# A change to a kernel

A Trainium2 kernel in raw Bass. Each change is traced through the code before it is run; then its result is given, and at the end why.

## The inputs

From the reference program:

~~~python
kernel_name = 'mk_adaln_d1_jaxref_r4_8db7de'
~~~

The reference program's inputs, by name, type and shape:

~~~text
L0_attn_in_features: float32 [8, 512, 256]
L0_attn_q_proj_weight: float32 [256, 256]
L0_attn_k_proj_weight: float32 [256, 256]
L0_attn_v_proj_weight: float32 [256, 256]
L0_attn_o_proj_weight: float32 [256, 256]
L0_ffn_ln_g: float32 [256]
L0_ffn_ln_b: float32 [256]
L0_ffn_wq: float32 [256, 256]
L0_ffn_wk: float32 [256, 256]
L0_ffn_wv: float32 [256, 256]
L0_ffn_wo: float32 [256, 256]
L0_ffn_gate_w: float32 [8, 256]
L0_ffn_w1: float32 [8, 256, 1024]
L0_ffn_b1: float32 [8, 1024]
L0_ffn_w2: float32 [8, 1024, 256]
L0_ffn_b2: float32 [8, 256]
L0_c: float32 [8, 256]
L0_wmod: float32 [256, 1536]
~~~

## The kernel

This version passes the check below. Parts that the changes do not touch are left out, as marked.

~~~python
import itertools
from contextlib import ExitStack
import numpy as np
import concourse.bass as bass
from concourse import mybir
F32 = mybir.dt.float32
BF16 = mybir.dt.bfloat16
I32 = mybir.dt.int32
ALU = mybir.AluOpType
ACT = mybir.ActivationFunctionType
AX_X = mybir.AxisListType.X
P = 128
LN_EPS = 1e-5
GATE_MIN = 0.25
NEWTON = 3
GUESS_STEPS = 3
ROOT_STEPS = GUESS_STEPS + 1 + 4 * NEWTON
MASKED = -1e30
LEAD = 8
FIRST_LEAD = 7
HEADS = (16, 32)
WIDTH = (16, 8)
CAUSAL = (True, False)
M_PARTS = 3
SLICES = 8
FIRST_SLICES = ((0, 4, 6), (0, 3, 5))
Q_COPIES = ((0, 3, False), (0, 2, False), (0, 1, False))
K_COPIES = ((0, 3, True), (1, 2, True), (2, 1, True))
BLANK_SLICES = ((3, 7), (6, 7))
TILES = 2
# ... lines 31 to 37 stand in the diff
LOOPS = BATCHES - 2
UNITS = ((0, 1), (2, 3, 4, 5))
T_STEPS = 4
VALUES_SLOT = (3, 1)
ROWS_AFTER = 2
NORMALISE_AFTER = 3
TURN_SLOT = 1
NEWTON_PIECE = 3 + GUESS_STEPS
LN_PIECES = NEWTON_PIECE + 3
def head_at(k):
    return k // 2 + k % 2 * (GROUP // 2)
def tile_rows(k):
    first = head_at(k) * TILES // GROUP * TILE_ROWS
    return slice(first, first + TILE_ROWS)
def column_of(a, g, i, k):
    per = GROUP // TILES
    return (g % (UNIT_HEADS // GROUP) * PASSES[a] + i) * per + head_at(k) % per
PIECES = {"ffn_sum": 2, "expert_in": 2, "expert_out": 4}
SLOTS = GROUP
def in_pieces(*item):
    return [(*item, part) for part in range(PIECES[item[0]])]
def one_each(steps):
    return [(step,) for step in steps]
def attention(main, lead, beside, handed=(), hand_on=None, rows_after=(ROWS_AFTER, ROWS_AFTER), sooner={}):
    out, waiting = [], {}
    for at, item in handed:
        waiting.setdefault(at, []).append(item)
    def later(at, item):
        at = sooner.get(item, at)
        if at is not None:
            waiting.setdefault(at, []).append(item)
    count = max(len(main), len(lead))
    early = set()
    for p in range(count):
        steps = lead[p] if p < len(lead) else ()
        for h, half in enumerate((range(2), range(2, SLOTS))):
            if p < len(main):
                for k in half:
# ... lines 76 to 81 left out
            ready = [item for k in half for item in waiting.pop((p, k), [])]
# ... lines 83 to 94 left out
        if p < len(main):
# ... lines 96 to 100 left out
            if s % T_STEPS == T_STEPS - 1:
                half = p * 2 + 2 + VALUES_SLOT[a] // 2 + 1
# ... lines 103 to 107 left out
    for p, k in sorted(waiting):
        if hand_on is None:
            out += waiting[p, k]
        else:
            hand_on += [((p - count, k), i) for i in waiting[p, k]]
# ... lines 113 to 118 left out
def place(plan, at, items, every=1):
    for n, item in enumerate(items):
        plan.setdefault(at + n * every, []).append(item)
def place_at(plan, ats, items):
    for at, item in zip(ats, items, strict=True):
# ... lines 124 to 126 left out
def layernorm_items(off, n):
    return [("layernorm", off, n, piece) for piece in range(LN_PIECES)]
def place_norm(plan, ats, off, n):
    place_at(plan, ats, layernorm_items(off, n))
def features_items(off, n):
    return [("to_features", off, n, c) for c in range(2)]
def v_items(a, off):
    return [("v", off, a, t) for t in range(T_STEPS)]
def qk_items(a, off):
    return [("qk", off, a, t, oc, half) for t in range(2) for oc in range(2) for half in range(2)]
def out_items(off):
    return [("attention_out", off, t) for t in range(T_STEPS)]
def place_experts(plan, off, at):
    place(plan, at, [("head_features", off, 1, 0), ("head_features", off, 1, 1)], SLOTS)
    place_at(plan, (at + 2 * SLOTS, at + 3 * SLOTS), [("ffn_sum", off, 0), ("ffn_sum", off, 1)])
    place(plan, at + 3 * SLOTS, [("keep_x", off + 1)])
    for j, start in ((0, at + 4 * SLOTS), (1, at + 8 * SLOTS)):
# ... lines 144 to 156 left out
def sections():
    norm = layernorm_items(0, 0)
    start = [("load_x", 0), *norm[:NEWTON_PIECE + 1]]
    norm_1, qk_0 = layernorm_items(1, 0), qk_items(0, 0)
    scale = [*norm[NEWTON_PIECE + 1:]]
    first = [("load_x", 1), *features_items(0, 0)]
    for n, item in enumerate(qk_0):
# ... lines 164 to 171 stand in the diff
    place_at(beside, (18, 22, 26), qk_items(0, 1)[:3])
    main = steps_of_attention(0, 0) + steps_of_attention(1, 0)
    ahead = one_each(main)
    early, handed = [], []
    before += attention([], ahead[:FIRST_LEAD], beside, hand_on=early, sooner={("max_rows", 0, 0, 0): (4, 1)})
# ... lines 177 to 196 stand in the diff
    beside = {}
    place_at(beside, (1, 3, 5, 7), v_items(1, 0))
    place_at(beside, (9, 11), features_items(0, 1))
# ... lines 200 to 207 stand in the diff
    place(beside, 0, [("load_x", 2), ("load_expert_in", 0, 0), ("load_expert_out", 0, 0), ("stacks", 0, 4)])
    place(beside, 7, [("bias_part", 0, 0), ("bias_columns", 0)])
    place_at(beside, (11, 13), [("head_features", 1, 0, 0), ("head_features", 1, 0, 1)])
    place_norm(beside, (8, 10, 12, 14, 14, 14, 15, 24, 25), 2, 0)
    place_at(beside, (15, 17, 19, 23), out_items(1))
    place(beside, 28, [("load_residual", 2)])
# ... lines 214 to 216 left out
    place(beside, 35, [("stacks", 0, 5)])
    place_norm(beside, (34, 36, 38, 40, 41, 42, 42, 52, 54), 1, 1)
    place_at(beside, (55, 60, 60), [("ffn_input", 1, 0), ("ffn_input", 1, 1), ("load_mod", 2)])
    place_at(beside, (77, 81), features_items(1, 1))
    place_norm(beside, (70, 72, 74, 76, 76, 77, 77, 86, 87), 1, 2)
    place(beside, 75, [("stacks", 2, 0)])
    place_at(beside, (91, 93), features_items(1, 2))
    place_at(beside, (95, 97, 99, 103), v_items(1, 1))
    place(beside, 103, [("stacks", 2, 1)])
    place_at(beside, range(107, 139, 4), qk_items(1, 1))
    place(beside, n1 + 7, [("keep_v", 1)])
    place(beside, n1 + 18, [("stacks", 1, 2)])
    place(beside, n1 + 36, [("stacks", 1, 3)])
    place_experts(beside, 0, n1 + 15)
    place(beside, n1 + 64, [("load_gate", 1)])
    ahead = steps_of_attention(0, 1)[LEAD:] + steps_of_attention(2, 0) + steps_of_attention(1, 1)[:LEAD]
    left = []
    loop = attention(steps_of_attention(0, 1) + steps_of_attention(2, 0), one_each(ahead), beside, handed, left)
    assert handed == turn_on(left)
    beside = {}
    place(beside, 0, [("stacks", 0, 4), ("load_expert_in", 0, 0), ("load_expert_out", 0, 0)])
    place(beside, 7, [("bias_part", 0, 0), ("bias_columns", 0)])
# ... lines 239 to 241 left out
    place(beside, 34, [("ffn_input", 1, 0), ("ffn_input", 1, 1)])
    place_norm(beside, (43, 44, 45, 46, 46, 46, 46, 50, 51), 1, 2)
    place(beside, 35, [("stacks", 0, 5)])
# ... lines 245 to 248 left out
    for u, at in zip(UNITS[1], (88, 103, 135, 167), strict=True):
# ... lines 250 to 255 left out
    ahead = steps_of_attention(0, 1)[LEAD:] + steps_of_attention(1, 1)
    after = attention(steps_of_attention(0, 1) + steps_of_attention(1, 1), one_each(ahead), beside, handed)
    after = [item for item in after if item != ("keep_x", 2)]
# ... lines 259 to 304 left out
def build(nc, x, wq1, wk1, wv1, wo1, ln_g, ln_b, wq2, wk2, wv2, wo2, w1, b1, w2, b2, c, wmod, out):
    _, S, D = x.shape
    E, _, F = w1.shape
    T = S // P
    C = D // P
    FT = F // P
# ... lines 311 to 314 left out
    q_dram = [nc.dram_tensor("q_parts0", (2, SLICES, D, S), BF16, kind="Internal").ap(),
              nc.dram_tensor("q_parts1", (2, C, SLICES, P, S), BF16, kind="Internal").ap()]
    k_dram = [nc.dram_tensor("k_parts0", (2, SLICES, D, S), BF16, kind="Internal").ap(),
              nc.dram_tensor("k_parts1", (2, C, SLICES, P, S), BF16, kind="Internal").ap()]
    mod_dram = nc.dram_tensor("mod_rows", (BATCHES, 4 * D), F32, kind="Internal").ap()
    with ExitStack() as ctx:
# ... lines 321 to 324 left out
        def sem(name):
            return ctx.enter_context(nc.semaphore(name))
# ... lines 327 to 331 left out
        q_stack = [sb("q_stack%d" % n, [P, UNIT_HEADS, S], BF16) for n in range(3)]
        k_stack = [sb("k_stack%d" % n, [P, UNIT_HEADS, S], BF16) for n in range(3)]
        probs = [sb("probs%d" % n, [P, GROUP, S]) for n in range(2)]
        v_tile = [sb("v_tile%d" % a, [P, T, HEADS[a], WIDTH[a] + 1]) for a in range(2)]
        w_qkv = [[sb("w%s%d" % (n, a), [P, C, D]) for n in "qkv"] for a in range(2)]
        w_o = [sb("wo%d" % a, [P, C, D]) for a in range(2)]
        w_in = sb("w_in", [P, C, F])
        w_out = sb("w_out", [P, FT, D])
        v_next = sb("v_next", [P, T, HEADS[1], WIDTH[1]])
# ... lines 341 to 346 left out
        ffn_xT_next = sb("ffn_xT_next", [P, C, S])
        ffn_xT = sb("ffn_xT", [P, C, S])
        act_T = sb("act_T", [P, C, S])
        parts = [sb("parts%s" % n, [P, 3, C, S], BF16) for n in "qk"]
        rest = sb("rest", [P, 2, S])
# ... lines 352 to 355 left out
        out_raw = sb("out_raw", [P, 2, S])
        inv_sum = sb("inv_sum", [P, T * GROUP])
        heads = sb("heads", [P, T, D])
        heads_T = sb("heads_T", [P, C, S])
        expert_xT = sb("expert_xT", [P, C, S])
        hidden_T = sb("hidden_T", [P, FT, EXP_TOK])
        y_out = sb("y_out", [P, 2, 2, D])
# ... lines 363 to 367 left out
        b1_T = sb("b1_T", [P, E * FT])
        b1_cur = sb("b1_cur", [P, 2, FT])
# ... lines 370 to 372 left out
        mean_var = sb("mean_var", [P, 3, T, 2])
        rstd = sb("rstd", [P, 3, T])
        root = sb("root", [P, 3, 2, T])
# ... lines 376 to 382 stand in the diff
        def stage(tile, at, shape):
            n = shape[0] * shape[1]
            flat_tile = tile[:, :, :].rearrange("p a s -> p (a s)")[:, at:at + n]
            return flat_tile.rearrange("p (c d) -> p c d", c=shape[0])
        stage_w = [stage(w_in, C * D * i, (C, D)) for i in range(4)]
        stage_w2 = [stage(w_out, C * D * i, (C, D)) for i in range(2)]
        stage_b1 = stage(w_out, 2 * C * D, (1, P))[:, 0, :]
# ... lines 390 to 397 left out
        ffn_weights_in = sem("ffn_weights_in")
# ... lines 399 to 406 left out
        mod_rows_made = sem("mod_rows_made")
        mod_cols_made = sem("mod_cols_made")
# ... lines 409 to 415 stand in the diff
        residual_loaded = sem("residual_loaded")
        v_kept = sem("v_kept")
# ... lines 418 to 422 left out
        rstd_made = [sem("rstd_made%d" % n) for n in range(3)]
# ... lines 424 to 428 left out
        stack_loaded = [sem("stack_loaded%d" % u) for u in range(6)]
# ... lines 430 to 444 left out
        main_names = ("before", "loop", "after")
        def number(fill):
            return fill[1]
        def wait(eng, semaphore, value):
            if value > 0:
                eng.wait_ge(semaphore, value)
        def filled_by(name, item):
            return fills[name, item] if (name, item) in fills else fills[name, (*item, 0)]
        def walk(eng, share, names, in_pieces=False):
            for name, items in plan:
                if name not in names:
                    continue
                if not in_pieces:
                    items = [i[:-1] if i[0] in PIECES else i for i in items
                             if i[0] not in PIECES or i[-1] == PIECES[i[0]] - 1]
                for turn in range(LOOPS if name == "loop" else 1):
                    for item in items:
                        if item[0] in share:
                            fs = [(bank, turn * per_loop[bank] + n) for bank, n in filled_by(name, item)]
                            share[item[0]](item[1] + turn + (LOOPS if name == "after" else 0), fs, *item[2:])
# ... lines 465 to 468 left out
        def buffer_of(u, b):
            if (b == 0 and u < 2 or b == BATCHES - 1 and u >= 2):
                return (u + 1) % 3
            return u % 3
        def buffer_free(u, b):
            per = 2 * T
            one, all_one = values_done[1], steps_of[1]
            if u < 2:
                if b < 2:
                    return values_done[0], per * b * u
                return one, all_one * (b - 2) + per * (u + 2)
            if b == BATCHES - 1:
                return one, all_one * (b - 1) + per * u if u < 5 else all_one * b + per
            if u == 2:
                return (values_done[0], 2 * per) if b == 0 else (one, all_one * b)
            if u == 5:
                return one, all_one * b + per
            return values_done[0], 2 * per * (b + 1) + per * (u - 2)
        def unit_of(a, h):
            return UNITS[a][h // UNIT_HEADS]
        stack_dmas = [4 + 4, 4 + 4, 2 + 2, 2 + 2, 2 + 2, 2 + 2]
        copies = 4 * len(Q_COPIES)
        steps_of = [T * h // GROUP for h in HEADS]
        def load_stack(eng, b, u, dram, stack, rows):
            a = 0 if u in UNITS[0] else 1
            at = u % 2 * UNIT_HEADS
            per = GROUP // TILES
            columns = UNIT_HEADS // TILES * PASSES[a]
            src = dram[0][b % 2] if a == 0 else dram[1][b % 2, (u - 2) // 2]
            src = src.rearrange("i (d h) s -> (i d) h s", d=WIDTH[a])[:, at:at + UNIT_HEADS, :]
            src = src.rearrange("(i r) (g t k) s -> t i r g (k s)", r=TILE_ROWS, t=TILES, k=per)
            for t in range(TILES):
                dst = stack[buffer_of(u, b)][t * TILE_ROWS:(t + 1) * TILE_ROWS, 0:columns, :]
# ... lines 502 to 507 stand in the diff
        block = ctx.enter_context(nc.Block())
        @block.sync
        def _(sp):
# ... lines 511 to 519 left out
            def load_mod(b, f):
# ... lines 521 to 525 left out
            def load_gate(b, f):
                wait(sp, y_made, 2 * b + 1)
                sp.dma_start(gb_bc[:, :], mod_dram[b, 3 * D:4 * D].partition_broadcast(P)).then_inc(gate_loaded, 16)
                for j in range(2):
                    sp.dma_start(b2_bc[:, j, :], b2[(b * 2 + j) % E].partition_broadcast(P)).then_inc(gate_loaded, 16)
# ... lines 531 to 533 left out
            def load_expert_in(b, f, j):
                e = (b * 2 + j) % E
                if b == 0 and j == 0:
                    sp.wait_ge(pro_drained, 9)
                    sp.wait_ge(perm_done, 4)
# ... lines 539 to 544 left out
            def load_expert_out(b, f, j):
                e = (b * 2 + j) % E
                if b == 0 and j == 0:
                    sp.wait_ge(pro_drained, 9)
                    sp.wait_ge(perm_done, 4)
                wait(sp, y_made, 2 * b + j + 1)
                sp.dma_start(w_out[:, :, :], w2[e].rearrange("(f p) n -> p f n", p=P)).then_inc(w_out_loaded, 16)
            def qk(b, f, a, t, oc, half):
                if half == 0:
                    return
                wait(sp, split_made[a], 8 * b + 2 * (2 * t + oc) + 2)
                dram = (q_dram, k_dram)[t][a][b % 2]
                dst = dram[:, oc * P:(oc + 1) * P, :] if a == 0 else dram[oc]
                dst = dst.rearrange("i p s -> p i s")
                for at, (part, n, again) in zip(FIRST_SLICES[a], (Q_COPIES, K_COPIES)[t], strict=True):
                    src = parts[t][:, part:part + 1, oc, :].broadcast_to([P, n, S]) if again else parts[t][:, part:part + n, oc, :]
                    sp.dma_start(dst[:, at:at + n, :], src).then_inc(parts_stored[a], 16)
            def stacks(b, f, u):
                a = 0 if u in UNITS[0] else 1
# ... lines 564 to 570 stand in the diff
            def max_rows(b, f, a, g):
                groups = HEADS[a] // GROUP
                u = unit_of(a, g * GROUP)
                per, at = GROUP // TILES, column_of(a, g, PASSES[a] - 1, 0)
                wait(sp, max_split[a], 4 * groups * b + 4 * g + 4)
                for m in range(M_PARTS):
                    dst = q_stack[buffer_of(u, b)][MAX_ROW + m:P:TILE_ROWS, at:at + per, :]
                    sp.dma_start(dst.rearrange("p h (q t) -> p (h q) t", t=P), max_parts[:, g % 2, m, :]).then_inc(max_stored[a][g % 2], 16)
            def expert_out(b, f, j, k):
                if k == 0:
                    return
                wait(sp, y_made, 2 * b + j + 2)
                half = out[b].rearrange("(j t p) d -> j p t d", j=2, p=P)[j]
                sp.dma_start(half, y_out[:, j, :, :]).then_inc(y_stored[j], 16)
# ... lines 585 to 606 stand in the diff
                      "load_expert_in": load_expert_in, "load_expert_out": load_expert_out, "qk": qk,
                      "stacks": stacks, "max_rows": max_rows, "expert_in": expert_in, "expert_out": expert_out}, main_names)
            for j in range(2):
                sp.wait_ge(y_stored[j], 16 * BATCHES + 1)
        @block.gpsimd
        def _(pool):
# ... lines 613 to 615 left out
            for a in range(2):
                pool.memset(v_tile[a][:, :, :, WIDTH[a]:WIDTH[a] + 1], 1.0).then_inc(const_made, 1)
            pool.wait_ge(const_made, 5)
            pool.affine_select(out=ident[:, :], in_=ident[:, :], compare_op=ALU.not_equal, fill=1.0, base=0,
# ... lines 620 to 627 stand in the diff
                cols = slice(half * (S // 2), (half + 1) * (S // 2))
                bank, _ = f[0]
                wait(pool, drained[bank], number(f[0]) + 1)
                if t == 0 and oc == 0:
                    other, count = previous(a, b)
                    wait(pool, parts_stored[other], 16 * copies * count)
                pool.tensor_copy(parts[t][:, 1, oc, cols], rest[:, buf, cols]).then_inc(second_made[a], 1)
                wait(pool, second_made[a], n + 1)
                pool.tensor_tensor(parts[t][:, 2, oc, cols], rest[:, buf, cols], parts[t][:, 1, oc, cols], ALU.subtract)\
                    .then_inc(split_made[a], 1)
            def max_rows(b, f, a, g):
# ... lines 639 to 642 left out
                per = [48 * (h // GROUP // 2) for h in HEADS]
                if g >= 2:
                    wait(pool, max_stored[a][buf], per[a] * b + 48 * (g // 2))
                else:
                    other, count = previous(a, b)
                    wait(pool, max_stored[other][buf], per[other] * count)
# ... lines 649 to 666 left out
            def ffn_input(b, f, half):
                for t in range(2 * half, 2 * half + 2):
                    wait(pool, normed_made[1], T * (b - 1) + t + 1)
                    pool.tensor_tensor(ffn_x[:, t, :], normed[1][:, t, :], mod_bc[:, 1, :], ALU.mult).then_inc(ffn_scaled, 1)
                for t in range(2 * half, 2 * half + 2):
                    wait(pool, ffn_scaled, T * b + t + 1)
                    pool.tensor_tensor(ffn_x[:, t, :], ffn_x[:, t, :], mod_bc[:, 2, :], ALU.add).then_inc(ffn_x_made, 1)
            def attention_out(b, f, t):
# ... lines 675 to 677 left out
                pool.tensor_tensor(x1[:, t, :], x1[:, t, :], x_again[:, t, :], ALU.add).then_inc(x1_made, 1)
            def expert_out(b, f, j, k):
# ... lines 680 to 684 left out
                pool.tensor_tensor(y_out[:, j, :, :], y_out[:, j, :, :], x_res[:, 2 * j:2 * j + 2, :], ALU.add)\
                    .then_inc(y_made, 1)
            def bias_part(b, f, piece):
                wait(pool, gate_loaded, 48 * (b + 1))
                for j in range(2):
                    pool.tensor_tensor(b2_bc[:, j, :], b2_bc[:, j, :], gb_bc[:, :], ALU.mult).then_inc(bias_gated, 1)
                wait(pool, x1_made, T * (b + 1))
                for j in range(2):
                    wait(pool, bias_gated, 2 * b + j + 1)
# ... lines 694 to 717 stand in the diff
        def _(act):
            with nc.allow_non_contiguous_dma("a few kilobytes"):
                for cc in range(C):
# ... lines 721 to 723 left out
            act.wait_ge(small_in, 16 * C)
            nc.scalar.activation(silu[:, 0, :, :], c_T[:, :, :], ACT.Exp, scale=-1.0).then_inc(silu_exp, 1)
            act.dma_start(stage_w[2], wv1.rearrange("(c p) n -> p c n", p=P)).then_inc(weights_in, 16)
# ... lines 727 to 735 stand in the diff
                a = 0 if u in UNITS[0] else 1
# ... lines 737 to 745 stand in the diff
            def qk(b, f, a, t, oc, half):
                (bank, n), = f
                wait(act, filled[bank], number(f[0]) + 1)
                if t == 0 and oc == 0 and half == 0:
                    other, count = previous(a, b)
                    wait(act, parts_stored[other], 16 * copies * count)
                cols = slice(half * (S // 2), (half + 1) * (S // 2))
                nc.scalar.activation(parts[t][:, 0, oc, cols], region[bank][:, 0:S // 2], ACT.Copy).then_inc(top_made[a], 1)
            last_v = {}
            def v(b, f, a, t):
# ... lines 756 to 758 left out
                d = WIDTH[a]
                dst = v_tile[0][:, t, :, 0:d] if a == 0 and b != 1 else next_values(a)[:, t, :, :]
                nc.scalar.activation(dst, region[bank][:, 0:D].rearrange("p (h d) -> p h d", d=d), ACT.Copy)\
                    .then_inc(drained[bank], 1)
            def to_features(b, f, n, cc):
# ... lines 764 to 775 left out
            def scores(b, f, a, s, k):
# ... lines 777 to 785 left out
                nc.scalar.activation(probs[s % 2][:, head_at(k), q0:S], region[bank][:, q0:S], ACT.Exp,
                                     scale=float(WIDTH[a]) ** -0.5).then_inc(drained[bank], 1)
# ... lines 788 to 818 left out
            def bias_columns(b, f):
                for j in range(2):
                    e = (b * 2 + j) % E
                    nc.scalar.activation(b1_cur[:, j, :], b1_T[:, e * FT:(e + 1) * FT], ACT.Copy).then_inc(b1_made, 1)
            def first_v(b, f):
                wait(act, values_done[0], steps_of[0] * b)
                wait(act, drained["side"], number(last_v[0]) + 1)
                nc.scalar.activation(v_tile[0][:, :, :, 0:WIDTH[0]], next_values(0), ACT.Copy).then_inc(first_v_kept, 1)
            def keep_v(b, f):
                wait(act, values_done[1], steps_of[1] * b)
                nc.scalar.activation(v_tile[1][:, :, :, 0:WIDTH[1]], v_next[:, :, :, :], ACT.Copy).then_inc(v_kept, 1)
# ... lines 830 to 845 left out
        def _(pe):
# ... lines 847 to 866 left out
            def to_features(b, f, n, cc):
                (bank, _), = f
                start_fill(f[0])
                if n == 1:
                    wait(pe, ffn_x_made, T * (b + 1))
                    src = ffn_x
                else:
                    wait(pe, normed_made[n], T * (b + 1))
                    src = normed[n % 2]
                for t in range(T):
                    ins = pe.transpose(region[bank][:, t * P:(t + 1) * P], src[:, t, cc * P:(cc + 1) * P], ident[:, :])
# ... lines 878 to 883 left out
            def to_features_noted(b, f, n, cc):
                to_features(b, f, n, cc)
                features_fill[n, cc] = f[0]
            def qk(b, f, a, t, oc, half):
                (bank, _), = f
                if t == 0 and oc == 0 and half == 0:
                    wait_drained([features_fill[2 * a, c2] for c2 in range(C)], bank)
                start_fill(f[0])
                if b == 0 and a == 1:
                    wait(pe, perm_done, 4)
                cols = slice(half * (S // 2), (half + 1) * (S // 2))
                for cc in range(C):
                    ins = pe.matmul(region[bank][:, 0:S // 2], w_qkv[a][t][:, cc, oc * P:(oc + 1) * P], act_T[:, cc, cols],
                                    start=(cc == 0), stop=(cc == C - 1))
                ins.then_inc(filled[bank], 1)
            def v(b, f, a, t):
# ... lines 900 to 903 left out
                for cc in range(C):
                    ins = pe.matmul(region[bank][:, 0:D], act_T[:, cc, t * P:(t + 1) * P], w_qkv[a][2][:, cc, :],
                                    start=(cc == 0), stop=(cc == C - 1))
                ins.then_inc(filled[bank], 1)
            maxima_fill, pair_bank = {}, {}
            def maxima(b, f, a, s, k):
# ... lines 910 to 916 stand in the diff
                start_fill(f[0])
                maxima_fill[g] = f[0]
                if k % 2 == 0:
                    pair_bank["max"] = bank
                    return
                for i in range(PASSES[a]):
                    for kk, to in ((k - 1, pair_bank["max"]), (k, bank)):
                        rows, at = tile_rows(kk), column_of(a, g, i, kk)
                        last = i == PASSES[a] - 1
                        ins = pe.matmul(region[to][:, 0:keys], q_stack[buf][rows, at, qt * P:(qt + 1) * P],
                                        k_stack[buf][rows, at, 0:keys], start=(i == 0), stop=last)
# ... lines 928 to 934 left out
            def scores(b, f, a, s, k):
                g, kt = s // T, s % T
                u = unit_of(a, g * GROUP)
                buf = buffer_of(u, b)
# ... lines 939 to 948 left out
                for i in range(PASSES[a]):
                    for kk, to in ((k - 1, pair_bank["scores"]), (k, bank)):
                        rows, at = tile_rows(kk), column_of(a, g, i, kk)
                        last = i == PASSES[a] - 1
                        ins = pe.matmul(region[to][:, q0:S], k_stack[buf][rows, at, kt * P:(kt + 1) * P],
# ... lines 954 to 1007 left out
            def ffn_sum(b, f, mc, cc):
# ... lines 1009 to 1012 left out
                ins = pe.matmul(region[bank], w_o[1][:, cc, mc * P:(mc + 1) * P], heads_T[:, cc, :],
# ... lines 1014 to 1035 left out
            def expert_out(b, f, j, k, part):
                (bank, _), = f
                if part == 0:
# ... lines 1039 to 1042 left out
                for ft in range(2 * part, 2 * part + 2):
                    ins = pe.matmul(region[bank][:, 0:D], hidden_T[:, ft, k * P:(k + 1) * P],
                                    w_out[:, ft, :], start=(ft == 0), stop=(ft == FT - 1))
                if part == 3:
                    ins.then_inc(filled[bank], 1)
            walk(pe, {"to_features": to_features_noted, "qk": qk}, ("first",), in_pieces=True)
# ... lines 1049 to 1055 stand in the diff
                       (region["max1"][0:BATCHES, 0:D], 512, 768), (region["max1"][0:BATCHES, D:2 * D], 1280, 1536))
            for dst, lo, hi in rows_at:
                st, o = (stage_mod, 0) if hi <= 768 else (stage_mod2, 768)
                for cc in range(C):
                    ins = pe.matmul(dst, silu[:, 0, cc, :], st[:, cc, lo - o:hi - o], start=(cc == 0), stop=(cc == C - 1))
# ... lines 1061 to 1065 left out
            walk(pe, {"v": v}, ("second",), in_pieces=True)
            pe.wait_ge(pro_drained, 9)
            pe.wait_ge(mod_rows_made, 4)
            walk(pe, {"to_features": to_features_noted, "qk": qk, "v": v, "maxima": maxima,
# ... lines 1070 to 1073 left out
        def _(dve):
            v = nc.vector
            def first_guess(b, n, part):
                a, y, t = root[:, n, 0, :], rstd[:, n, :], root[:, n, 1, :]
                if part:
                    wait(dve, rstd_made[n], ROOT_STEPS * b + part)
                if part == 0:
                    ins = v.tensor_scalar(a, mean_var[:, n, :, 1], LN_EPS, None, ALU.add)
                elif part == 1:
                    ins = v.tensor_scalar(t.bitcast(I32), a.bitcast(I32), 1, None, ALU.logical_shift_right)
                else:
                    ins = v.tensor_scalar(y.bitcast(I32), t.bitcast(I32), -1.0, float(0x5F3759DF), ALU.mult, ALU.add)
                ins.then_inc(rstd_made[n], 1)
            def scale_and_modulate(half):
                for t in range(2 * half, 2 * half + 2):
                    v.scalar_tensor_tensor(out=ffn_x[:, t, :], in0=x1[:, t, :], scalar=mean_var[:, 1, t, 0:1],
                                           in1=mod_bc[:, 1, :], op0=ALU.subtract, op1=ALU.mult).then_inc(ffn_scaled, 1)
                for t in range(2 * half, 2 * half + 2):
                    wait(dve, ffn_scaled, t + 1)
                    v.scalar_tensor_tensor(out=ffn_x[:, t, :], in0=ffn_x[:, t, :], scalar=rstd[:, 1, t:t + 1],
                                           in1=mod_bc[:, 2, :], op0=ALU.mult, op1=ALU.add).then_inc(ffn_x_made, 1)
            def layernorm(b, f, n, piece):
                src = (x_in, x1, ffn_x)[n]
                if n == 0 and piece == 0:
                    wait(dve, x_loaded, 16 * (b + 1))
                elif n == 1 and piece < 2:
                    wait(dve, x1_made, T * b + 2 * piece + 2)
                elif n == 2 and piece < 2:
                    wait(dve, ffn_x_made, T * b + 2 * piece + 2)
                if piece < 2:
                    for t in range(2 * piece, 2 * piece + 2):
                        v.bn_stats(stats[:, n, t, :], src[:, t, :]).then_inc(stats_made[n], 1)
                elif piece == 2:
                    for t in range(T):
                        wait(dve, stats_made[n], T * b + t + 1)
                        v.bn_aggr(mean_var[:, n, t, :], stats[:, n, t, :]).then_inc(moments_made[n], 1)
                elif piece < 3 + GUESS_STEPS:
# ... lines 1111 to 1117 stand in the diff
                    dst = normed[n % 2]
                    if n == 1 and b == 0:
                        scale_and_modulate(half)
                        return
# ... lines 1122 to 1127 stand in the diff
                (bank, _), = f
                if cc == 0:
                    v.tensor_copy(mod_cur[:, :], mod_T[:, :, b:b + 1].rearrange("p k b -> p (k b)"))\
# ... lines 1131 to 1134 left out
                v.tensor_scalar(act_T[:, cc, :], region[bank], mod_cur[:, C + cc:C + cc + 1], mod_cur[:, cc:cc + 1],
                                ALU.mult, ALU.add).then_inc(drained[bank], 1)
            def qk(b, f, a, t, oc, half):
                (bank, _), = f
                n = 2 * (2 * t + oc) + half
# ... lines 1140 to 1145 left out
                cols = slice(half * (S // 2), (half + 1) * (S // 2))
                v.tensor_tensor(rest[:, oc % 2, cols], region[bank][:, 0:S // 2], parts[t][:, 0, oc, cols], ALU.subtract)\
                    .then_inc(drained[bank], 1)
            def maxima(b, f, a, s, k):
                g, qt = s // T, s % T
                bank, _ = f[0]
                wait(dve, filled[bank], number(f[0]) + 1)
                at = head_at(k) * T + qt
                dst = neg_max[:, g % 2, at:at + 1]
                if CAUSAL[a]:
                    keys = (qt + 1) * P
                    v.tensor_tensor_reduce(region[bank][:, 0:keys], region[bank][:, 0:keys], causal[:, S - keys:S],
                                           1.0, -3e38, ALU.add, ALU.max, dst).then_inc(drained[bank], 1)
                else:
                    v.tensor_reduce(dst, region[bank], AX_X, ALU.max).then_inc(drained[bank], 1)
            def max_rows(b, f, a, g):
# ... lines 1162 to 1168 left out
                v.tensor_scalar(max_row[:, g % 2, :], side[0:GROUP * T, 0:P], -1.0, None, ALU.mult)\
                    .then_inc(drained["side"], 1)
            def normalise(b, f, a, g):
                groups = HEADS[a] // GROUP
                d = WIDTH[a]
# ... lines 1174 to 1178 left out
                dst = heads[:, :, g * GROUP * d:(g + 1) * GROUP * d].rearrange("p t (k d) -> p t k d", d=d)
                v.tensor_tensor(dst, turned[:, :, :, 0:d], inv.unsqueeze(3).broadcast_to([P, T, GROUP, d]), ALU.mult)\
                    .then_inc(drained["side"], 1)
            def attention_out(b, f, t):
# ... lines 1183 to 1187 left out
                v.tensor_tensor(x1[:, t, :], region[bank][:, 0:D], mod_bc[:, 0, :], ALU.mult).then_inc(drained[bank], 1)
            def ffn_sum(b, f, mc):
# ... lines 1190 to 1192 left out
                v.tensor_tensor(expert_xT[:, mc, :], region[bank], ffn_xT[:, mc, :], ALU.add).then_inc(drained[bank], 1)
            def expert_out(b, f, j, k):
                (bank, _), = f
                wait(dve, filled[bank], number(f[0]) + 1)
# ... lines 1197 to 1202 stand in the diff
            dve.wait_ge(silu_step, 1)
            v.reciprocal(silu[:, 2, :, :], silu[:, 1, :, :]).then_inc(silu_step, 1)
            dve.wait_ge(silu_step, 2)
            v.tensor_tensor(silu[:, 0, :, :], silu[:, 2, :, :], c_T[:, :, :], ALU.mult).then_inc(silu_step, 1)
            d = WIDTH[0]
            for i, bank in enumerate((region["max0"], region["max1"])):
                dve.wait_ge(pro_filled, i + 1)
                for ic in range(C):
                    v.tensor_copy(w_qkv[0][i][:, ic, :].rearrange("p (d h) -> p h d", d=d),
                                  bank[:, ic * D:(ic + 1) * D].rearrange("p (h d) -> p h d", d=d)).then_inc(pro_drained, 1)
            walk(dve, {"layernorm": layernorm}, ("scale",))
# ... lines 1214 to 1216 left out
            v.tensor_scalar(mod_T[:, C:2 * C, :], cols[:, C:2 * C, :], 1.0, None, ALU.add).then_inc(mod_cols_made, 1)
            dve.wait_ge(mod_cols_made, 2)
            walk(dve, {"layernorm": layernorm, "to_features": to_features, "qk": qk}, ("first",))
            for i, bank, dst in ((2, outb, w_qkv[0][2]), (3, region["max2"], w_o[0])):
                dve.wait_ge(pro_filled, i + 2)
                for ic in range(C):
                    v.tensor_copy(dst[:, ic, :], bank[:, ic * D:(ic + 1) * D]).then_inc(pro_drained, 1)
            dve.wait_ge(pro_filled, 6)
            v.tensor_copy(b1_T[:, :], region["scores1"][:, 0:E * FT]).then_inc(pro_drained, 1)
            dve.wait_ge(pro_filled, 8)
            gates = ((0, region["max1"][0:BATCHES, 0:D]), (1, region["max1"][0:BATCHES, D:2 * D]))
            for k, src in gates:
                v.tensor_scalar(gate_tmp[:, k, 0, :], src, 0.0, 2.0, ALU.is_ge, ALU.mult).then_inc(gate_step, 1)
                v.tensor_scalar(gate_tmp[:, k, 1, :], src, -1.0, None, ALU.mult).then_inc(gate_step, 1)
            dve.wait_ge(gate_step, 4)
            for k, src in gates:
                v.tensor_tensor(gate_tmp[:, k, 1, :], src, gate_tmp[:, k, 1, :], ALU.max).then_inc(gate_step, 1)
            dve.wait_ge(gate_step, 6)
            v.tensor_scalar(gate_tmp[:, :, 1, :], gate_tmp[:, :, 1, :], GATE_MIN, None, ALU.max).then_inc(gate_step, 1)
            dve.wait_ge(gate_step, 7)
            for k, row in ((0, 0), (1, 3)):
                v.scalar_tensor_tensor(out=mod_row[:, row, :], in0=gate_tmp[:, k, 0, :], scalar=-1.0,
# ... lines 1239 to 1252 stand in the diff
        "L0_attn_o_proj_weight", "L0_ffn_ln_g", "L0_ffn_ln_b", "L0_ffn_wq", "L0_ffn_wk", "L0_ffn_wv", "L0_ffn_wo",
        "L0_ffn_w1", "L0_ffn_b1", "L0_ffn_w2", "L0_ffn_b2", "L0_c", "L0_wmod"]
_OUTS = [((8, 512, 256), "float32")]
# ... lines 1256 to 1270 left out
~~~

## The check

Each version is built for the chip and then run in the instruction-level simulator with its race detector on. The run must end, and the outputs must be finite and agree with the reference within bounds. A version can fail by a data race, a semaphore race, a deadlock, NaN or inf, wrong values, a read of memory that it has not written, or a refusal by the build. The simulator fills memory that was never written with NaN and refuses most reads of bytes that still belong to an earlier tile. The race detector takes semaphore waits and drains, with what follows from them, as order. Queue order serves between TensorE's matmuls and transposes, except in the row-tile case below; on another engine it does not order a compute instruction's write after an earlier compute instruction's read, whatever the distance. It also counts as data races, when nothing orders them, two engines on one PSUM bank and 32-partition quadrant, reads included; two matmuls from different row tiles of one tiling mode into one bank and quadrant; and two Pool instructions in which different Q7 cores both read or both write the same 16 partitions, the cores being counted from each operand's start partition. A wait on an engine's compute instruction covers its earlier compute instructions. Most reads of SBUF or PSUM bytes last written under another tensor's name are refused, padding included.

## Change 1, to the kernel above

~~~diff
--- before.py
+++ after.py
@@ -31,7 +31,6 @@
 TILE_ROWS = 64
 PASSES = (2, 1)
 MAX_ROW = 61
-ONES_DMAS = 18
 UNIT_HEADS = 8
 GROUP = 4
 BATCHES = 8
@@ -164,8 +163,10 @@
         first.append(item)
         first += norm_1[n - 3:n - 2] if 3 <= n < 7 else norm_1[4:NEWTON_PIECE + 1] if n == 7 else []
     second = [*v_items(0, 0), ("stacks", 0, 0)]
-    before = [("stacks", 0, 1)]
+    before = []
     beside = {}
+    place(beside, 4, [("stacks", 0, 1)])
+    place(beside, 12, [("ffn_weights", 0)])
     place(beside, 1, norm_1[NEWTON_PIECE + 1:])
     place_at(beside, (5, 7), features_items(1, 0))
     place(beside, 8, [("load_residual", 0), ("load_mod", 0)])
@@ -177,20 +178,20 @@
     beside = {}
     place_at(beside, (1, 7, 9, 13, 17), qk_items(0, 1)[3:])
     place_at(beside, (23, 27, 31, 35), v_items(0, 1))
-    place(beside, 25, [("stacks", 1, 0)])
+    place(beside, 22, [("stacks", 1, 0)])
     place(beside, 38, [("stacks", 1, 1)])
     place(beside, 67, [("first_v", 1)])
     place_at(beside, (72, 72), [("head_features", 0, 0, 0), ("head_features", 0, 0, 1)])
     norm_1, norm_2 = layernorm_items(0, 1), layernorm_items(0, 2)
     place_at(beside, (75, 75, 77), out_items(0)[:3])
     place(beside, 77, [norm_1[0], out_items(0)[3]], 0)
-    place(beside, 79, norm_1[1:NEWTON_PIECE + 1], 0)
+    place(beside, 79, norm_1[1:], 0)
     place(beside, 82, [("load_residual", 1), ("load_gate", 0)])
-    place(beside, 83, norm_1[NEWTON_PIECE + 1:] + norm_2[:NEWTON_PIECE + 1], 0)
-    place(beside, 91, [("load_mod", 1)])
-    half = 3 * len(main) // 4
+    place(beside, 80, norm_2[:NEWTON_PIECE + 1], 0)
+    place(beside, 82, [("load_mod", 1)])
+    half = 20
     left = []
-    before += attention(main[:half], ahead[FIRST_LEAD:], beside, early, left, rows_after=(1, ROWS_AFTER),
+    before += attention(main[:half], ahead[FIRST_LEAD:half + FIRST_LEAD + 1], beside, early, left, rows_after=(1, ROWS_AFTER),
                         sooner={("normalise", 0, 0, 3): (17, 3)})
     before += [item for kind in ("values", "sums_out", "max_rows", "normalise") for at, item in left if item[0] == kind]
     before += norm_2[NEWTON_PIECE + 1:] + features_items(0, 2) + qk_items(1, 0) + [("stacks", 0, 2)]
@@ -200,8 +201,9 @@
     place(beside, 14, [("keep_v", 0), ("keep_x", 0)])
     place(beside, 13, [("stacks", 0, 3)])
     first_2 = steps_of_attention(0, 1)[:LEAD]
-    lead = [(), (), tuple(first_2[0:2]), tuple(first_2[2:4]), *one_each(first_2[4:])]
-    before += attention(main[half:], lead, beside, hand_on=handed)
+    lead = ahead[half + FIRST_LEAD + 1:]
+    lead += [()] * (len(main) - half - len(first_2) - len(lead)) + one_each(first_2)
+    before += attention(main[half:], lead, beside, hand_on=handed, rows_after=(1, ROWS_AFTER))
     handed.sort()
     n1 = SLOTS * T_STEPS * HEADS[1] // GROUP
     beside = {}
@@ -376,7 +378,6 @@
         c_T = sb("c_T", [P, C, BATCHES])
         silu = sb("silu", [P, 3, C, BATCHES])
         spare = sb("spare", [P, 1])
-        ones = y_out[0:P // SLICES, 0, :, :].rearrange("p t d -> p (t d)").bitcast(BF16)[:, 0:S]
         blank = x_res[:, :, :].rearrange("p t d -> p (t d)").bitcast(BF16).rearrange("p (i s) -> p i s", s=S)
         mod_row = hidden_T[0:BATCHES, 0:4, :]
         gate_tmp = hidden_T[0:BATCHES, 4:8, :].rearrange("b (k i) d -> b k i d", k=2)
@@ -409,7 +410,10 @@
         mod_stored = sem("mod_stored")
         perm_done = sem("perm_done")
         ones_made = sem("ones_made")
-        ones_in = sem("ones_in")
+        blank_made = sem("blank_made")
+        blank_in = [sem("blank_in%d" % n) for n in range(2)]
+        half_loaded = sem("half_loaded")
+        b1_in = sem("b1_in")
         x_loaded = sem("x_loaded")
         mod_loaded = sem("mod_loaded")
         gate_loaded = sem("gate_loaded")
@@ -502,6 +506,31 @@
                 dst = dst.rearrange("r (g i k) s -> r g i (k s)", i=PASSES[a], k=per)
                 for i in range(PASSES[a]):
                     eng.dma_start(dst[0:rows, :, i, :], src[t][i][0:rows]).then_inc(stack_loaded[u], 16)
+        def load_first_stack(eng, dram, stack, rows):
+            per = GROUP // TILES
+            src = dram[0][0].rearrange("i (d h) s -> (i d) h s", d=WIDTH[0])[:, 0:UNIT_HEADS, :]
+            src = src.rearrange("(i r) (g t k) s -> g i t r k s", r=TILE_ROWS, t=TILES, k=per)
+            for g in range(UNIT_HEADS // GROUP):
+                for i in range(PASSES[0]):
+                    at = column_of(0, g, i, 0)
+                    for t in range(TILES):
+                        dst = stack[buffer_of(0, 0)][t * TILE_ROWS:t * TILE_ROWS + rows, at:at + per, :].rearrange("r k s -> r (k s)")
+                        eng.dma_start(dst, src[g, i, t, 0:rows].rearrange("r k s -> r (k s)"))\
+                           .then_inc(stack_loaded[0] if g else half_loaded, 16)
+        def newton_step(eng, b, n, part):
+            a, y, t = root[:, n, 0, :], rstd[:, n, :], root[:, n, 1, :]
+            wait(eng, rstd_made[n], ROOT_STEPS * b + part)
+            if part == GUESS_STEPS:
+                ins = eng.tensor_scalar(a, a, -0.5, None, ALU.mult)
+            elif part % 4 == 0:
+                ins = eng.tensor_tensor(t, y, y, ALU.mult)
+            elif part % 4 == 1:
+                ins = eng.tensor_tensor(t, t, a, ALU.mult)
+            elif part % 4 == 2:
+                ins = eng.tensor_scalar(t, t, 1.5, None, ALU.add)
+            else:
+                ins = eng.tensor_tensor(y, t, y, ALU.mult)
+            ins.then_inc(rstd_made[n], 1)
         def next_values(a):
             return v_next[:, :, :, :].rearrange("p t h d -> p t (h d)").rearrange("p t (h d) -> p t h d", d=WIDTH[a])
         products = TILE_ROWS - P // SLICES
@@ -564,7 +593,15 @@
                 wait(sp, parts_stored[a], 16 * copies * (b + 1))
                 wait(sp, *buffer_free(u, b))
                 if b == 0 and u == 0:
-                    sp.wait_ge(ones_in, 16 * ONES_DMAS)
+                    sp.wait_ge(blank_in[0], 16 * 2)
+                elif b == 0 and u == 1:
+                    wait(sp, ones_made, 2)
+                elif b == 1 and u == 0:
+                    sp.wait_ge(blank_in[1], 16 * 6)
+                    sp.wait_ge(ones_made, 3)
+                if b == 0 and u == 0:
+                    load_first_stack(sp, q_dram, q_stack, TILE_ROWS)
+                    return
                 load_stack(sp, b, u, q_dram, q_stack, TILE_ROWS)
                 if b or u not in (0, 2):
                     load_stack(sp, b, u, k_dram, k_stack, products)
@@ -585,22 +622,18 @@
             walk(sp, {"load_x": load_x}, ("start",))
             for i, w in enumerate((wq1, wk1)):
                 sp.dma_start(stage_w[i], w.rearrange("(c p) n -> p c n", p=P)).then_inc(first_in, 16)
-            sp.wait_ge(ones_made, 2)
-            for n in range(2):
-                src = blank[:, 0:2, :]
+            sp.wait_ge(blank_made, 1)
+            def store_blanks(a, n):
                 for i in range(2):
-                    for half in range(C):
-                        dst = q_dram[0][n, BLANK_SLICES[0][i], half * P:(half + 1) * P, :]
-                        sp.dma_start(dst, blank[:, 0, :]).then_inc(ones_in, 16)
-                for oc in range(C):
-                    dst = q_dram[1][n, oc, BLANK_SLICES[1][0]:SLICES].rearrange("i p s -> p i s")
-                    sp.dma_start(dst, blank[:, 0:2, :]).then_inc(ones_in, 16)
-            for n in range(3):
-                for t in range(TILES):
-                    rows = slice((t + 1) * TILE_ROWS - P // SLICES, (t + 1) * TILE_ROWS)
-                    sp.dma_start(k_stack[n][rows, :, :], ones.unsqueeze(1).broadcast_to([P // SLICES, UNIT_HEADS, S]))\
-                      .then_inc(ones_in, 16)
+                    if a == 0:
+                        dst = q_dram[0][n, BLANK_SLICES[0][i]].rearrange("(h p) s -> p h s", p=P)
+                    else:
+                        dst = q_dram[1][n, :, BLANK_SLICES[1][i]].rearrange("h p s -> p h s")
+                    sp.dma_start(dst, blank[:, 0:2, :]).then_inc(blank_in[a or n], 16)
+            store_blanks(0, 0)
             walk(sp, {"load_x": load_x, "qk": qk, "stacks": stacks}, ("first", "second"))
+            for a, n in ((0, 1), (1, 0), (1, 1)):
+                store_blanks(a, n)
             sp.wait_ge(mod_rows_made, 4)
             sp.dma_start(mod_dram[:, :], mod_row[:, :, :].rearrange("b v d -> b (v d)")).then_inc(mod_stored, 16)
             walk(sp, {"load_x": load_x, "load_residual": load_residual, "load_mod": load_mod, "load_gate": load_gate,
@@ -620,8 +653,7 @@
                                pattern=[[-1, P]], channel_multiplier=1).then_inc(const_made, 1)
             pool.affine_select(out=causal[:, S - P:S], in_=causal[:, S - P:S], compare_op=ALU.is_ge, fill=MASKED,
                                base=0, pattern=[[-1, P]], channel_multiplier=1).then_inc(const_made, 1)
-            pool.memset(ones, 1.0).then_inc(ones_made, 1)
-            pool.memset(blank, 0.0).then_inc(ones_made, 1)
+            pool.memset(blank[:, 0:2, :], 0.0).then_inc(blank_made, 1)
             def qk(b, f, a, t, oc, half):
                 n = 8 * b + 2 * (2 * t + oc) + half
                 buf = oc % 2
@@ -694,24 +726,11 @@
                     for t in range(2 * j, 2 * j + 2):
                         pool.tensor_tensor(x_res[:, t, :], x1[:, t, :], b2_bc[:, j, :], ALU.add).then_inc(res_made, 1)
             def layernorm(b, f, n, piece):
-                if piece == NEWTON_PIECE:
+                if piece == NEWTON_PIECE and not (b == 0 and n):
                     for step in range(GUESS_STEPS, ROOT_STEPS):
-                        newton_step(b, n, step)
-            def newton_step(b, n, part):
-                a, y, t = root[:, n, 0, :], rstd[:, n, :], root[:, n, 1, :]
-                wait(pool, rstd_made[n], ROOT_STEPS * b + part)
-                if part == GUESS_STEPS:
-                    ins = pool.tensor_scalar(a, a, -0.5, None, ALU.mult)
-                elif part % 4 == 0:
-                    ins = pool.tensor_tensor(t, y, y, ALU.mult)
-                elif part % 4 == 1:
-                    ins = pool.tensor_tensor(t, t, a, ALU.mult)
-                elif part % 4 == 2:
-                    ins = pool.tensor_scalar(t, t, 1.5, None, ALU.add)
-                else:
-                    ins = pool.tensor_tensor(y, t, y, ALU.mult)
-                ins.then_inc(rstd_made[n], 1)
+                        newton_step(pool, b, n, step)
             walk(pool, {"layernorm": layernorm, "qk": qk}, ("start", "first"))
+            pool.memset(k_stack[0][:, :, :], 1.0).then_inc(ones_made, 1)
             walk(pool, {"layernorm": layernorm, "qk": qk, "max_rows": max_rows, "scores": scores, "ffn_input": ffn_input, "bias_part": bias_part,
                         "attention_out": attention_out, "expert_out": expert_out}, main_names)
         @block.scalar
@@ -727,9 +746,7 @@
             act.dma_start(stage_mod[:, :, 512:768], mod_cols[:, :, 512:768]).then_inc(gates_in, 16)
             act.dma_start(stage_mod2, mod_cols[:, :, 768:1536]).then_inc(gates_in, 16)
             act.dma_start(stage_w[3], wo1.rearrange("(c p) n -> p c n", p=P)).then_inc(weights_in, 16)
-            act.dma_start(stage_b1[0:E * FT, :], b1.rearrange("e (f p) -> (e f) p", p=P)).then_inc(ffn_weights_in, 16)
-            for w, st in ((wq2, stage_w2[0]), (wk2, stage_w2[1]), (wv2, w_qkv[1][2][:, :, :]), (wo2, w_o[1][:, :, :])):
-                act.dma_start(st, w.rearrange("(c p) n -> p c n", p=P)).then_inc(ffn_weights_in, 16)
+            act.dma_start(stage_b1[0:E * FT, :], b1.rearrange("e (f p) -> (e f) p", p=P)).then_inc(b1_in, 16)
             def stacks(b, f, u):
                 if b or u not in (0, 2):
                     return
@@ -737,9 +754,13 @@
                 wait(act, parts_stored[a], 16 * copies)
                 wait(act, *buffer_free(u, b))
                 if u == 0:
-                    act.wait_ge(ones_in, 16 * ONES_DMAS)
-                load_stack(act, b, u, k_dram, k_stack, products)
+                    act.wait_ge(ones_made, 1)
+                if u:
+                    load_stack(act, b, u, k_dram, k_stack, products)
                 if u == 0:
+                    load_first_stack(act, k_dram, k_stack, products)
+                    for w, st in ((wq2, stage_w2[0]), (wk2, stage_w2[1]), (wv2, w_qkv[1][2][:, :, :]), (wo2, w_o[1][:, :, :])):
+                        act.dma_start(st, w.rearrange("(c p) n -> p c n", p=P)).then_inc(ffn_weights_in, 16)
                     with nc.allow_non_contiguous_dma("a few kilobytes"):
                         act.dma_start(lng_T[:, :], ln_g.rearrange("(c p) -> p c", p=P)).then_inc(affine_in, 16)
                         act.dma_start(lnb_T[:, :], ln_b.rearrange("(c p) -> p c", p=P)).then_inc(affine_in, 16)
@@ -910,7 +931,11 @@
                 g, qt = s // T, s % T
                 u = unit_of(a, g * GROUP)
                 buf = buffer_of(u, b)
-                if g * GROUP % UNIT_HEADS == 0 and qt == 0 and k == 0:
+                if b == 0 and s == 0 and a == 0 and k == 0:
+                    pe.wait_ge(half_loaded, 16 * stack_dmas[0])
+                elif b == 0 and s == T_STEPS and a == 0 and k == 0:
+                    pe.wait_ge(stack_loaded[0], 16 * stack_dmas[0])
+                elif g * GROUP % UNIT_HEADS == 0 and qt == 0 and k == 0:
                     wait(pe, stack_loaded[u], 16 * stack_dmas[u] * (b + 1))
                 bank, _ = f[0]
                 keys = (qt + 1) * P if CAUSAL[a] else S
@@ -1049,7 +1074,7 @@
             pe.wait_ge(weights_in, 32)
             turn_weight(2, outb)
             turn_weight(3, region["max2"])
-            pe.wait_ge(ffn_weights_in, 16 * 5)
+            pe.wait_ge(b1_in, 16)
             pe.transpose(region["scores1"][:, 0:E * FT], stage_b1[0:E * FT, :], ident[0:E * FT, 0:E * FT]).then_inc(pro_filled, 1)
             pe.wait_ge(gates_in, 32)
             rows_at = ((region["max0"][0:BATCHES, 0:2 * D], 768, 1280),
@@ -1111,7 +1136,11 @@
                     if piece == 3:
                         wait(dve, moments_made[n], T * (b + 1))
                     first_guess(b, n, piece - 3)
-                elif piece > NEWTON_PIECE:
+                elif piece == NEWTON_PIECE:
+                    if b == 0 and n:
+                        for step in range(GUESS_STEPS, ROOT_STEPS):
+                            newton_step(dve, b, n, step)
+                else:
                     half = piece - NEWTON_PIECE - 1
                     if half == 0:
                         wait(dve, rstd_made[n], ROOT_STEPS * (b + 1))
@@ -1122,6 +1151,13 @@
                     for t in range(2 * half, 2 * half + 2):
                         v.tensor_scalar(dst[:, t, :], src[:, t, :], mean_var[:, n, t, 0:1], rstd[:, n, t:t + 1],
                                         ALU.subtract, ALU.mult).then_inc(normed_made[n], 1)
+            def ffn_weights(b, f):
+                dve.wait_ge(ffn_weights_in, 16 * 4)
+                d = WIDTH[1]
+                for t in range(2):
+                    for ic in range(C):
+                        v.tensor_copy(w_qkv[1][t][:, ic, :].rearrange("p (c d h) -> p c h d", c=C, d=d),
+                                      stage_w2[t][:, ic, :].rearrange("p (c h d) -> p c h d", c=C, d=d)).then_inc(perm_done, 1)
             def to_features(b, f, n, cc):
                 if n:
                     return
@@ -1197,6 +1233,8 @@
                 if k == 0:
                     wait(dve, y_stored[j], 16 * b + 1)
                 v.tensor_tensor(y_out[:, j, k, :], region[bank][:, 0:D], gb_bc[:, :], ALU.mult).then_inc(drained[bank], 1)
+            for n in (buffer_of(0, 0), buffer_of(1, 0)):
+                v.memset(k_stack[n][:, :, :], 1.0).then_inc(ones_made, 1)
             walk(dve, {"layernorm": layernorm}, ("start",))
             dve.wait_ge(silu_exp, 1)
             v.tensor_scalar(silu[:, 1, :, :], silu[:, 0, :, :], 1.0, None, ALU.add).then_inc(silu_step, 1)
@@ -1239,14 +1277,8 @@
                                        in1=gate_tmp[:, k, 1, :], op0=ALU.add, op1=ALU.mult).then_inc(mod_rows_made, 1)
             v.tensor_scalar(mod_row[:, 1, :], region["max0"][0:BATCHES, D:2 * D], 1.0, None, ALU.add).then_inc(mod_rows_made, 1)
             v.tensor_copy(mod_row[:, 2, :], region["max0"][0:BATCHES, 0:D]).then_inc(mod_rows_made, 1)
-            dve.wait_ge(ffn_weights_in, 16 * 5)
-            d = WIDTH[1]
-            for t in range(2):
-                for ic in range(C):
-                    v.tensor_copy(w_qkv[1][t][:, ic, :].rearrange("p (c d h) -> p c h d", c=C, d=d),
-                                  stage_w2[t][:, ic, :].rearrange("p (c h d) -> p c h d", c=C, d=d)).then_inc(perm_done, 1)
             dve.wait_ge(const_made, 7)
-            walk(dve, {"layernorm": layernorm, "to_features": to_features, "qk": qk, "maxima": maxima,
+            walk(dve, {"ffn_weights": ffn_weights, "layernorm": layernorm, "to_features": to_features, "qk": qk, "maxima": maxima,
                        "max_rows": max_rows, "normalise": normalise, "attention_out": attention_out,
                        "ffn_sum": ffn_sum, "expert_out": expert_out}, main_names)
 _INS = ["L0_attn_in_features", "L0_attn_q_proj_weight", "L0_attn_k_proj_weight", "L0_attn_v_proj_weight",
~~~

### Trace

1. Hunks in order.
- `ONES_DMAS` is removed.
- `("stacks", 0, 1)` moves to slot 4 and a new item `("ffn_weights", 0)` goes to slot 12 of the lead-only section.
- The two-batch section is cut at `half = 20` instead of 24. Leads are split 7, 21, 4, then 8 of the next attention. `load_mod` and the norm items move to 79..82.
- The `ones` view of `y_out` goes. Semaphores `blank_made`, `blank_in[2]`, `half_loaded`, `b1_in` arrive and `ones_in` leaves.
- `load_first_stack` and a shared `newton_step` are added.
- SP `stacks` gets new waits, and blank stores are split in two places.
- Pool memsets half of `blank`, then all of `k_stack[0]`. DVE memsets `k_stack[1]` and `k_stack[2]`.
- ACT loads the first k stack and then the four FFN weights.
- PE waits on `half_loaded` and `b1_in`.
- DVE runs Newton for b=0, n>0, and the weight permutation becomes a plan item.

2. Do the ones reach the right buffers? `buffer_of(0,0)` = 1, `buffer_of(1,0)` = 2, `buffer_of(0,1)` = 0. DVE sets 1 then 2; Pool sets 0. With `products` = 64-16 = 48, k loads write rows 0..47 of each half, so rows 48..63 and 112..127 keep 1.0. Every later load also uses `products`, so the ones survive.

3. `ones_made` is incremented by two engines. Can Pool's increment satisfy `act.wait_ge(ones_made, 1)`? Pool's memset follows its "start"/"first" walk. There `newton_step(pool, 0, 0, 3)` waits for `rstd_made[0]` to reach 3, which DVE raises after its two memsets. A wait on a DVE instruction covers the earlier ones, so value 1 means buffer 1, value 2 buffers 1 and 2, and value 3 all. The waits are ACT u=0: 1; SP (0,1): 2; SP (1,0): 3. Each matches its buffer, so there is no ambiguous increment.

4. Blanks. `store_blanks(0,0)` issues 2 DMAs on `blank_in[0]`, total 32; the wait is `16 * 2`. The later three calls have `a or n` = 1, 1, 1: 6 DMAs, total 96; the wait is `16 * 6`. Shapes: `(h p) s -> p h s` gives [128,2,512], and `h p s -> p h s` with h=C=2 gives the same. Slices written are 3,7 and 6,7, the complement of the copied ones.

5. Does unit (0,2), which reads `q_dram[1][0]`, wait for its blanks? Its own branch has none. SP runs `stacks(1,0)` at slot 22, before `("stacks", 0, 2)`, and that call waits for all 96. SP issues the q load itself, so the order holds.

6. `blank` is `x_res`, 4096 bytes per partition; the first two rows of 512 bf16 are zeroed and only those are read. Could Pool overwrite `x_res` while the late stores still read it? `bias_part` waits for `gate_loaded` 48. SP issues `load_gate(0)` at slot 82, behind the slot 22 wait on `blank_in[1]`. That closes the write after read.

7. First stack. `src` is "g i t r k s" with g=2, i=2, t=2, r=64, k=2. The h stride is S, so `(k s)` is contiguous. `at` is 0, 2 for g=0 and 4, 6 for g=1, the same columns as `column_of` in `maxima`. Per group and side there are 4 DMAs; q and k make 8 on `half_loaded` and 8 on `stack_loaded[0]`. PE waits 16*8 = 128 for each. At b=1 the ordinary wait is 256, reached by 8 more.

8. Can `max_rows(0,0,0)` write q rows 61..63 against the load? It writes columns 2:4, whose load is covered by `half_loaded` through PE, DVE and Pool. Group 1 loads land in 4:8, which is disjoint. At s=4, k=0 PE waits for group 1; at s=8 the third branch waits for `stack_loaded[1]` = 128.

9. Weights. `b1_in` gets 16, and PE waits 16 before its transpose. `ffn_weights_in` gets 64 from four DMAs, and DVE waits 64. The seen readers of `w_qkv[1]` and `w_o[1]` come after PE's `perm_done` 4, which follows that wait. Expert loads over `w_in` and `w_out` still wait for `perm_done` 4 and `pro_drained` 9 (4+4+1). ACT issues the DMAs inside `stacks(0,0)`, needing `parts_stored[0]` from prologue work that does not depend on DVE's slot 12 item. No cycle appears. The code that builds `fills` for a new item kind is left out.

10. Newton on DVE. Steps 3..15 each wait for `rstd_made[n]` equal to the step number, so same-engine dependencies are guarded, as the Trainium skill's VectorE page requires. The total is 3+13 = 16 = `ROOT_STEPS`. Pool skips exactly `b == 0 and n`, so nothing is done twice. Piece 7 waits for 16 before using `rstd`.

11. Plan split. Main 20 with lead `ahead[7:28]` = 21 gives slots 0..83; items at 79..82 fit. `ready` is popped even where p is 20. The second part has 12 main steps and leads 4 + 0 + 8 = 12. Both cuts fall on multiples of four, like 24, so leftover kinds should be the same.

12. Does `assert handed == turn_on(left)` hold? The last eight leads end at p=11 of 12, as they ended at 7 of 8. The first a=1 group ends at -5 in both. `rows_after` changes only its first entry; if it is indexed by attention, a=0 rows from lead p=3 do not cross the end. Its use is in left-out lines, though the first section already used the same tuple.

13. `stacks(0,3)` at slot 13 now comes while values are still running: it needs `values_done[0]` = 24, that is step 23 at p=3. SP blocks there. PE needs from SP next only max rows of (1, g=3) for step 28 at p=8, slot 32. The values of step 23 come soon after p=3. Maxima of unit 2 from p=4 rely on `stacks(0,2)`, already issued. So SP is released before PE depends on it. `stacks(0,2)` itself needs 16, already met by the 20 main steps.

14. `load_mod(1)` at 82 overwrites `mod_bc` read by `scale_and_modulate` at 79. The waits of `load_mod` are left out. The readers precede it in the plan, so a semaphore wait there can be met; no fault shows in print.

15. Weighing: counts, buffers and orders agree. The riskiest new access is the load into `k_stack` behind a semaphore shared by two engines, closed by Pool's `wait(eng, rstd_made[n], ...)` before its memset. Next is the late read of `blank`, closed by `sp.wait_ge(blank_in[1], 16 * 6)`. Remaining risk lies in left-out lines on `fills`, `load_mod` and the assertion. The forecast is a pass.

Verdict before the run: it passes the check (chance of passing: 77 in 100).

### Result

The version passed the check. It also gave the right result on a Trainium2 chip.

## Why change 1 passed

A near version read memory that it had not written, or went out of bounds:

~~~text
RuntimeError: Attempt to read data for sbuf tensor q_stack1 (id: 10) accessed memory that's uninitialized
~~~

From that version to this one:

~~~diff
--- before.py
+++ after.py
@@ -515,5 +515,5 @@
                     at = column_of(0, g, i, 0)
                     for t in range(TILES):
-                        dst = stack[0][t * TILE_ROWS:t * TILE_ROWS + rows, at:at + per, :].rearrange("r k s -> r (k s)")
+                        dst = stack[buffer_of(0, 0)][t * TILE_ROWS:t * TILE_ROWS + rows, at:at + per, :].rearrange("r k s -> r (k s)")
                         eng.dma_start(dst, src[g, i, t, 0:rows].rearrange("r k s -> r (k s)"))\
                            .then_inc(stack_loaded[0] if g else half_loaded, 16)
@@ -599,4 +599,5 @@
                 elif b == 1 and u == 0:
                     sp.wait_ge(blank_in[1], 16 * 6)
+                    sp.wait_ge(ones_made, 3)
                 if b == 0 and u == 0:
                     load_first_stack(sp, q_dram, q_stack, TILE_ROWS)
@@ -730,5 +731,5 @@
                         newton_step(pool, b, n, step)
             walk(pool, {"layernorm": layernorm, "qk": qk}, ("start", "first"))
-            pool.memset(k_stack[2][:, :, :], 1.0).then_inc(ones_made, 1)
+            pool.memset(k_stack[0][:, :, :], 1.0).then_inc(ones_made, 1)
             walk(pool, {"layernorm": layernorm, "qk": qk, "max_rows": max_rows, "scores": scores, "ffn_input": ffn_input, "bias_part": bias_part,
                         "attention_out": attention_out, "expert_out": expert_out}, main_names)
@@ -755,6 +756,4 @@
                 if u == 0:
                     act.wait_ge(ones_made, 1)
-                else:
-                    act.wait_ge(ones_made, 3)
                 if u:
                     load_stack(act, b, u, k_dram, k_stack, products)
@@ -1235,5 +1234,5 @@
                     wait(dve, y_stored[j], 16 * b + 1)
                 v.tensor_tensor(y_out[:, j, k, :], region[bank][:, 0:D], gb_bc[:, :], ALU.mult).then_inc(drained[bank], 1)
-            for n in range(2):
+            for n in (buffer_of(0, 0), buffer_of(1, 0)):
                 v.memset(k_stack[n][:, :, :], 1.0).then_inc(ones_made, 1)
             walk(dve, {"layernorm": layernorm}, ("start",))
~~~

The easiest place to break is the destination of `load_first_stack`. For batch 0, `buffer_of(0, 0)` takes the branch `b == 0 and u < 2` and returns (0+1)%3 = 1. In `maxima`, PE sets `buf = buffer_of(u, b)` and reads `q_stack[buf]` and `k_stack[buf]`, hence `q_stack1` and `k_stack1`. The passing line `dst = stack[buffer_of(0, 0)][...]` fills that same buffer, columns 0:4 for group 0 and 4:8 for group 1, all 64 rows of each half for q.

The near version wrote `stack[0]`. Its DMAs still raised `half_loaded` to 128, so PE's wait was met while nothing had filled `q_stack1`. The message names that tensor as uninitialized. The reading instruction is not named; likely it is the first `pe.matmul` in `maxima`. The deciding rule comes from the message and the check: a version can fail by a read of memory never written. A semaphore count shows that transfers landed, not where they landed.

The constant rows also hold. `products` is 48, so k loads leave rows 48..63 and 112..127 at 1.0. DVE fills buffers 1 and 2, Pool fills 0, and the waits for 1, 2 and 3 match the buffers of (0,0), (0,1) and (1,0).

The trace in hindsight. The forecast was right. Step 2 carries most weight: it computes `buffer_of(0,0)` = 1. Step 7 recounts correctly: 8 DMAs per group, 128 on each semaphore, and 256 for batch 1. It checks columns but never sets the destination `stack[buffer_of(0, 0)]` beside PE's `q_stack[buf]`, which is exactly where the near version broke. Step 15 ranks the constant rows as riskiest instead. Steps 9, 11, 12 and 14 leaned partly on left-out lines: the fills of the new item kind, the leftover kinds, the use of `rows_after`, and the waits of `load_mod`. The pass settles that the build's assertion holds and that the passing version runs without deadlock or race in the simulator.

To carry over. When a special-case loader replaces a general one over rotating buffers, check that its destination index equals the index its first reader computes. A completion count that matches does not show this.
